# A change to a kernel

A Trainium2 kernel in raw Bass. Each change is traced through the code before it is run; then its result is given, and at the end why.

## The inputs

From the reference program:

~~~python
kernel_name = 'mk_xattn_ffn_d1_seqx_r2_6bf6b0'
~~~

The reference program's inputs, by name, type and shape:

~~~text
x: float32 [32, 512, 512]
ctx_1024: float32 [32, 512, 512]
L0_ffn_W_exp: float32 [512, 2048]
L0_ffn_b_exp: float32 [2048]
L0_ffn_up_weights: float32 [11, 1024, 2, 2]
L0_ffn_up_bias: float32 [2048]
L0_ffn_down_weights: float32 [11, 1024, 2, 2]
L0_ffn_W_con: float32 [2048, 512]
L0_ffn_b_con: float32 [512]
L0_ffn_down_bias: float32 [512]
~~~

## The kernel

This version passes the check below. Parts that the changes do not touch are left out, as marked.

~~~python
import concourse.bass as bass
from concourse import mybir
from contextlib import ExitStack
def xattn_ffn_program(nc, x_in, ctx_in, w_exp, b_exp, up_w, up_bias, down_w, w_con, b_con, down_bias, out):
    f32 = mybir.dt.float32
    f32r = mybir.dt.float32r
    i32 = mybir.dt.int32
    ALU = mybir.AluOpType
    ACT = mybir.ActivationFunctionType
    P = 128
    B, S, D = x_in.shape
    H = w_exp.shape[1]
    KD = D // P
    KH = H // P
# ... lines 15 to 17 left out
    E = P // KH
    R = P // E
    G = 4
    Q = 32
    J = 4
    T = B * S // (J * P)
    STEPS_PER_BATCH = S // (Q * J)
    DECAY = 0.9
# ... lines 26 to 44 left out
    GROUPS = ((0, 2), (6, 7), (2, 6))
    NG = len(GROUPS)
# ... lines 47 to 54 left out
    with es:
        def sb(name, shape, dt=f32, stack=es):
            return stack.enter_context(nc.sbuf_tensor(name, shape, dt))
        def sem(name):
            return es.enter_context(nc.semaphore(name))
# ... lines 60 to 64 left out
        HX = sb("HX", [P, 2, R, P], stack=fold)
# ... lines 66 to 93 left out
        raw = sb("raw", [P, 2, KD, J * P])
# ... lines 95 to 103 left out
        xs = [sb("x0", [P, 2 * J, D]), xs1]
        kv = sb("kv", [P, J, D])
        kvT = sb("kvT", [P, D // Q, Q])
        decay = sb("decay", [P, D])
        bias_row = sb("bias_row", [P, D])
        ident = sb("ident", [P, P])
        scr = sb("scr", [P, 8 * P])
        carry = sb("carry", [P, D // Q])
        keep = sb("keep", [P, T + 1], i32)
        st1 = sb("st1", [P, J, 6])
        mv1 = sb("mv1", [P, J, 2])
# ... lines 115 to 118 left out
        ve2 = sb("ve2", [P, J])
        rstd2 = sb("rstd2", [P, J])
        neg_half = sb("neg_half", [P, J])
# ... lines 122 to 127 stand in the diff
        bcol = scr[:, 384:384 + 2 * KH]
        yb = scr[:, 448:448 + KH]
        ybt = scr[:, 512:512 + 4 * PAIRS].rearrange("p (e m) -> p e m", e=4)
        high_half = scr[:, 640:640 + R * KH // 2]
        high_full = scr[:, 768:768 + R * KH]
        bias_tmp = kvT[:, :, :].rearrange("p b i -> p (b i)")
# ... lines 134 to 146 left out
        ps = [es.enter_context(nc.psum_tensor(f"ps{i}", [P, 512], f32)) for i in range(8)]
        ps_a, ps_b, ps_c, ps_yb = ps[0:4]
        ps_ya = ps[4:8]
        end_bank = (ps_yb, ps_a, ps_c, ps_b)
        ps_f = ps[5:8]
# ... lines 152 to 175 left out
        low_matrix_ready = sem("low_matrix_ready")
        high_matrix_ready = sem("high_matrix_ready")
# ... lines 178 to 188 left out
        bias_row_ready = sem("bias_row_ready")
# ... lines 190 to 201 left out
        w1_stored = [[sem(f"w1_stored{i}_{g}") for g in range(len(GROUPS))] for i in range(2)]
# ... lines 203 to 205 left out
        squared = sem("squared")
        kv_turned = sem("kv_turned")
        carry_added = sem("carry_added")
# ... lines 209 to 214 stand in the diff
        rstd1_ready = sem("rstd1_ready")
        gated = sem("gated")
        x1_ready = sem("x1_ready")
# ... lines 218 to 223 left out
        xn_turned = sem("xn_turned")
        first_moved = [sem("first_xTa_moved"), sem("first_xTb_moved")]
        xT_moved = [sem("xTa_moved"), sem("xTb_moved")]
# ... lines 227 to 240 left out
        def wait(eng, semaphore, value):
            if isinstance(value, int) and value <= 0:
                return
            eng.wait_ge(semaphore, value)
        block = es.enter_context(nc.Block())
        def supers(eng, body):
            body(0, 0, first=True, last=False)
            for u in range(1, U):
                body(u, u % 2, first=False, last=(u == U - 1))
# ... lines 250 to 259 stand in the diff
            who = "dve" if who == "split" else who
            kept_so_far[who] += 1
            kept_count.append((who, kept_so_far[who]))
# ... lines 263 to 265 left out
        def fold_at(kind, i):
            return [(a, b) for a, b, _ in FOLD].index((kind, i))
# ... lines 268 to 277 left out
        def low_part(dn, stage, lane):
            rows, off, n = src_place(stage)
            return low_parts[dn][lane:lane + rows, off:off + n].rearrange("q (b x) -> q b x", b=2)
        def low_whole(dn, stage):
            rows, off, n = src_place(stage)
            return low_src[dn][0:rows, off:off + n].rearrange("q (x b) -> q b x", b=2)
        def parts_zero(dn):
            first, last = src_place(PARTED[0])[1], sum(src_place(PARTED[-1])[1:])
# ... lines 286 to 291 stand in the diff
        UP_DONE = LOWS + HIGH
        ALL_DONE = 2 * UP_DONE
        def path_stage(eng, cur, prev, coef, stage):
            lanes, outer = coef.shape[0], coef.shape[1]
            return eng.tensor_tensor(out=cur.rearrange("p (o a l) -> p o a l", o=outer, a=2),
                                     in0=prev.rearrange("p (o l) -> p o l", o=outer).unsqueeze(2)
                                     .to_broadcast([lanes, outer, 2, 1 << stage]), in1=coef, op=ALU.mult)
# ... lines 299 to 305 left out
        def w1_columns(w, r):
            return w[:, :, :, r:P:R].rearrange("p k c e -> p c k e")
        Zd = Z[:, :, :].rearrange("p a b -> p (a b)").rearrange("p (c h) -> p c h", c=KD)
        def kept(kind, i, bank):
# ... lines 310 to 316 left out
            if kind == "turn_high":
                return HX[:, 1, 4 * i:4 * i + 4, :].rearrange("p a b -> p (a b)"), whole
            if kind == "high_dn":
                return Zd[:, :, i:H:R], whole.rearrange("p (c m) -> p c m", c=KD)
            if kind == "turn_low":
                return LX[:, 1, 4 * i:4 * i + 4, :].rearrange("p a b -> p (a b)"), whole
            assert kind == "back"
# ... lines 324 to 334 left out
        def w2_space_free(eng, i):
# ... lines 336 to 338 left out
            elif slot in W2_W1F:
                eng.wait_ge(w1_lo, NG * (W2_W1F[slot] % NP + 1))
            elif slot == W2_APART:
                eng.wait_ge(w1_lo, NG)
            elif slot == 5:
                eng.wait_ge(w1_lo, NG * (NP - 1))
            elif slot == 12:
                eng.wait_ge(w1_lo, NG * NP)
# ... lines 347 to 349 left out
        def w1_stage(n, g):
            m0, m1 = GROUPS[g]
            if n % 2:
                return w1r[:, m0:m1, :, :]
            pos, first = ((6, 0), (6, 2), (4, 0))[g]
            return xop[:, pos, :, :, :].rearrange("p v c n -> p (v c n)").rearrange("p (m a n) -> p m a n", m=4, a=2)\
                [:, first:first + m1 - m0, :, :]
# ... lines 357 to 365 left out
        def ctx_rows_of(h):
            return raw[:, 1, :, :] if h else kv[:, :, :]
# ... lines 368 to 374 left out
        def load_coefs(eng, weights, dn):
            eng.dma_start(low_rows[dn], weights[0:len(WHOLE)].rearrange("s (k n) a b -> k s (n a b)", k=KH))\
               .then_inc(low_loaded[dn], NX)
            for stage in range(len(WHOLE), LOWS):
                rows, off, n = src_place(stage)
# ... lines 380 to 386 left out
        def load_high(eng, weights, dn):
            for b in range(HIGH):
                rows, off, n = src_place(b)
                top = KH >> (b + 1)
                src = weights[LOW + b].rearrange("(i l e n) x y -> i e l (n x y)", i=top, e=E, n=R)
                dst = high_src[dn][0:rows, off:off + n].rearrange("q (l n) -> q l n", l=1 << b)
                for i in range(top):
                    eng.dma_start(dst[i * E:(i + 1) * E], src[i]).then_inc(high_loaded[dn], NX)
        def store_last_row(eng, j, groups):
            end = U - 1
            eng.wait_ge(yb_out, end * (NP * J) + ((NP - 1) * J + j + 1))
            for g in groups:
                eng.dma_start(out_rows[g, end * 2 + 1][:, j, :], xs[end % 2][Q * g:Q * g + Q, J + j, :])\
                  .then_inc(out_stored, NX)
        turned_out = kv[:, :, :].rearrange("p j d -> p (j d)").rearrange("p (c q n) -> p c q n", q=G, n=P)
        def move_xT(eng, h, q, moved):
            for g in range(G):
                eng.dma_start(raw[Q * q:Q * q + Q, h, :, g * P:(g + 1) * P],
                              turned_out[Q * g:Q * g + Q, :, q, :]).then_inc(moved, NX)
        @block.sync
        def _(sp):
            def load_tokens(dst, h, rows, t, loaded):
                for g in range(G):
                    sp.dma_start(dst[Q * g:Q * g + Q, J * h:J * h + J, :], rows[g, t]).then_inc(loaded, NX)
# ... lines 411 to 418 left out
            load_tokens(xs[0], 0, x_rows, 0, x_loaded[0])
            load_tokens(xs[0], 1, x_rows, 1, x_loaded[1])
# ... lines 421 to 427 left out
            for q in range(4):
                cols = slice(q * R * D // 4, (q + 1) * R * D // 4)
                sp.dma_start(flat(Z[:, :, :])[:, cols], up_src[:, cols]).then_inc(z_loaded[q], NX)
            load_tokens(raw[:, 1, :, :], 0, ctx_rows, 1, ctx_loaded[1])
            wcon_src = w_con.rearrange("(k e r) d -> (k e) (r d)", e=E, r=R)
            sp.wait_ge(coef_spread, spread_count(1, LOWS - 1))
            for part in range(2):
                cols = slice(part * R * D // 2, (part + 1) * R * D // 2)
# ... lines 436 to 445 left out
            def store_w1(n):
                p = W1_ORDER[n]
                for g, (m0, m1) in enumerate(GROUPS):
                    sp.wait_ge(w1_lo, NG * n + g + 1)
                    sp.dma_start(w1_dram[p * NM + m0:p * NM + m1].rearrange("m p n -> p m n"),
                                 w1_stage(n, g).rearrange("p m a n -> p m (a n)").bitcast(f32))\
                      .then_inc(w1_store_of(n, g)[0], NX)
            def store_w2(i):
                k = W2_ORDER[i]
                who, count = kept_count[fold_at("low_dn", i)]
                sp.wait_ge(fold_kept[who], count)
                to, src = w2_dram[k % NP, :, k // NP], w2_slot(i)
                if W2_USE[i][0] != W2_APART:
# ... lines 459 to 475 stand in the diff
            store_w1(7)
            for i in range(5):
                store_w2(i)
# ... lines 479 to 484 left out
            def store(u, par):
                for h in range(2):
# ... lines 487 to 490 left out
                    for g in range(G):
                        sp.dma_start(out_rows[g, u * 2 + h], xs[par][Q * g:Q * g + Q, J * h:J * h + J, :])\
                          .then_inc(out_stored, NX)
            def load_x(u, par):
                wait(sp, out_stored, (u - 1) * (2 * G * NX))
                for h in range(2):
                    load_tokens(xs[par], h, x_rows, u * 2 + h, x_loaded[h])
            def body(u, par, first, last):
                go = not last
                for p in range(NP):
                    if go and p == 0 and not first:
                        sp.wait_ge(xT_moved[1], moved_by(u))
                        load_tokens(kv, 0, ctx_rows, u * 2 + 2, ctx_loaded[0])
                    for m in range(NM):
# ... lines 505 to 511 left out
                        if first and p == 0 and m == 4:
                            sp.wait_ge(first_moved[1], FIRST_MOVES * NX)
                            sp.wait_ge(xT_moved[1], moved_by(u))
# ... lines 515 to 523 left out
                        if go and p == int(first) and m == (2 if first else NM - 1):
                            sp.wait_ge(xlo_ready, (u + 1) * NM)
                            load_tokens(raw[:, 1, :, :], 0, ctx_rows, u * 2 + 3, ctx_loaded[1])
# ... lines 527 to 533 left out
                        if go and p == 4 and m < G:
                            if m == 0:
                                sp.wait_ge(xlo_ready, (u + 1) * NM)
                                sp.wait_ge(xn_turned, (u + 1) * (2 * J) + J)
                            move_xT(sp, 0, m, xT_moved[0])
                    if go and p == NP - 2:
                        sp.wait_ge(xn_turned, (u + 1) * (2 * J) + 2 * J)
                        for q in range(G):
                            move_xT(sp, 1, q, xT_moved[1])
# ... lines 543 to 552 left out
        def _(pool):
            nc.gpsimd.memset(ident[:, :], 0.0).then_inc(ident_zero, 1)
# ... lines 555 to 558 left out
            def choose(a, stage):
                rows = (P // 2) >> stage
# ... lines 561 to 592 left out
            nc.gpsimd.tensor_tensor(out=bias_row[:, :], in0=bias_row[:, :], in1=bias_tmp, op=ALU.add)\
                .then_inc(bias_row_ready, 1)
            pool.wait_ge(fold_made, fold_at("low_up", KH - 1) + 1)
            nc.gpsimd.memset(top_parts[1].bitcast(f32), 0.0).then_inc(top_zeroed, 1)
            def high_matrix(dn):
# ... lines 598 to 601 left out
                nc.gpsimd.tensor_tensor(
                    out=HX[:, dn, :, :].rearrange("p r (k e) -> p r k e", e=E),
                    in0=high_full.rearrange("p (r k) -> p r k", r=R).unsqueeze(3).to_broadcast([P, R, KH, E]),
                    in1=same_e.unsqueeze(1).unsqueeze(1).to_broadcast([P, R, KH, E]), op=ALU.mult)\
                    .then_inc(high_matrix_ready, 1)
            def rstd_rows(t):
                pool.wait_ge(mean1_ready, t * J + J)
                nc.gpsimd.tensor_tensor(out=ve1[:, :], in0=mv1[:, :, 1], in1=eps[:, :], op=ALU.add).then_inc(eps1_added, 1)
# ... lines 610 to 612 left out
            def rstd_gated(t, js=range(J)):
                for j in js:
                    pool.wait_ge(mean2_ready, t * J + (j + 1))
                    nc.gpsimd.tensor_tensor(out=ve2[:, j:j + 1], in0=mv2[:, j, 1:2], in1=eps[:, j:j + 1], op=ALU.add)\
                        .then_inc(eps2_added, 1)
                    pool.wait_ge(eps2_added, t * J + (j + 1))
                    nc.gpsimd.tensor_tensor(out=rstd2[:, j:j + 1], in0=ve2[:, j:j + 1], in1=neg_half[:, j:j + 1],
                                            op=ALU.pow).then_inc(rstd2_ready, 1)
            def add_bias(t, h, x, js=range(J)):
                for j in js:
                    pool.wait_ge(xn_ready, t * J + (j + 1))
                    nc.gpsimd.tensor_tensor(out=x[:, J * h + j, :], in0=x[:, J * h + j, :], in1=bias_row[:, :],
                                            op=ALU.add).then_inc(bias_added, 1)
            def weight_sums(n):
# ... lines 627 to 631 left out
                wait(pool, w1_lo, (n - 1) * NG)
                nc.gpsimd.tensor_tensor(out=s1, in0=a21, in1=a22, op=ALU.add).then_inc(wsum_ready, 1)
# ... lines 634 to 638 left out
            def first_moves(h):
                pool.wait_ge(xn_turned, (h + 1) * J)
                move_xT(pool, h, 2, first_moved[h])
                move_xT(pool, h, 3, first_moved[h])
            pool.wait_ge(neg_ready, 2)
            rstd_rows(0)
            rstd_gated(0)
            rstd_rows(1)
            pool.wait_ge(xn_turned, J)
            high_matrix(1)
# ... lines 649 to 668 stand in the diff
            n = 0
            def step(ins):
                nonlocal n
                n += 1
                ins.then_inc(yb_step, 1)
            for bit in range(HIGH):
# ... lines 675 to 679 left out
                for e in range(4):
                    step(nc.gpsimd.tensor_tensor(out=tt[:, e], in0=v[:, :, e % 2, :], in1=c[:, :, :, e], op=ALU.mult))
                pool.wait_ge(yb_step, n)
                for o in range(2):
                    step(nc.gpsimd.tensor_tensor(out=v[:, :, o, :], in0=tt[:, 2 * o], in1=tt[:, 2 * o + 1], op=ALU.add))
            pool.wait_ge(yb_step, n)
            nc.gpsimd.tensor_tensor(out=gelu_bias[:, :], in0=yb, in1=bcol[:, KH:2 * KH], op=ALU.add)\
                .then_inc(gelu_bias_ready, 1)
            pool.wait_ge(m_done, NM)
            add_bias(0, 0, xs[0])
            def body(u, x):
                for h in range(2):
                    rstd_rows(u * 2 + h)
                    rstd_gated(u * 2 + h)
                    add_bias(u * 2 + h, h, x)
            for u in range(1, U):
                body(u, xs[u % 2])
            end = U - 1
            pool.wait_ge(ya_out, U * J)
            for g in range(G):
                pool.dma_start(out_rows[g, end * 2], xs[end % 2][Q * g:Q * g + Q, 0:J, :]).then_inc(last_stored, NX)
        @block.scalar
        def _(act):
# ... lines 703 to 706 left out
            def fold_step(kind, i):
                n = fold_at(kind, i)
                bank = ps_f[n % 3]
                if kind == "low_dn":
                    act.wait_ge(fold_made, n + 1)
                    w2_space_free(act, i)
                    act.activation(w2_slot(i)[:, 0, :], bank[:, :], ACT.Copy).then_inc(hi_split, 1)
                    if i % 2:
                        act.wait_ge(hi_taken, i // 2 + 1)
                        act.activation(w2_slot(i - 1)[:, 1, :], ps_f[(n - 1) % 3][:, :], ACT.Copy)\
                           .then_inc(fold_kept["act"], 1)
                elif FOLD[n][2] == "act":
                    act.wait_ge(fold_made, n + 1)
                    act.activation(*kept(kind, i, bank), ACT.Copy).then_inc(fold_kept["act"], 1)
            def square(u, h):
                act.wait_ge(ctx_loaded[h], (u + 1) * (G * NX))
                act.activation(ctx_rows_of(h), ctx_rows_of(h), ACT.Square).then_inc(squared, 1)
            def coefs_hi(dn, stage):
                act.wait_ge(low_loaded[dn], LOW_LOADS * NX)
                act.wait_ge(parts_zeroed[dn], 1)
                act.activation(low_part(dn, stage, 0), low_whole(dn, stage), ACT.Copy).then_inc(coef_hi, 1)
            def weights_hi(n, groups=range(NG)):
                if n == 0:
                    act.wait_ge(bias_low, 1)
                    wait_kept(act, "high_up", R - 1)
                if n == 1:
                    act.wait_ge(top_spread, 2 * TOPS)
                for g in groups:
                    if g == 2:
                        act.wait_ge(wsum_ready, 4 * n + 4)
                    stored, count = w1_store_of(n, g)
                    wait(act, stored, count * NX)
                    act.activation(w1_stage(n, g)[:, :, 0, :], w1_group(n, g), ACT.Copy).then_inc(w1_hi, 1)
            def tokens_hi(u, m, first):
                if not first:
                    act.wait_ge(m_done, u * PER + (m + 1 - NM))
                if first and m == 0:
                    act.wait_ge(first_moved[0], FIRST_MOVES * NX)
                if m in (0, 1):
                    act.wait_ge(xT_moved[0], moved_by(u))
                elif m == 5:
                    if first:
                        act.wait_ge(first_moved[1], FIRST_MOVES * NX)
                    act.wait_ge(xT_moved[1], moved_by(u))
# ... lines 751 to 756 stand in the diff
                act.activation(top_part(dn, 0), top_whole(dn), ACT.Copy).then_inc(coef_hi, 1)
            act.wait_ge(ident_ready, 1)
            act.activation(scr[:, 1016:1024], ident[:, 0:8], ACT.Gelu)
# ... lines 760 to 767 left out
                        coefs_hi(1, stage)
                fold_step("WT", k)
            for k in range(KH):
# ... lines 771 to 776 stand in the diff
            act.wait_ge(path_product, UP_DONE)
            act.wait_ge(mask_ready, 1)
            for e in range(E):
                last = act.activation(HX[:, 0, :, :].rearrange("p r (k e) -> p r k e", e=E)[:, :, :, e],
                                      high_full.rearrange("p (r k) -> p r k", r=R), ACT.Copy, scale=same_e[:, e:e + 1])
            last.then_inc(high_matrix_ready, 1)
            for r in range(R):
                fold_step("high_up", r)
                if r == 6:
                    square(0, 1)
                    act.wait_ge(coef_spread, ALL_DONE)
                    act.activation(neg_ident[:, :], ident[:, :], ACT.Copy, scale=-1.0).then_inc(neg_ident_ready, 1)
# ... lines 789 to 810 stand in the diff
                fold_step("back", k)
            weights_hi(5)
            for k in range(4, 10):
                fold_step("back", k)
            weights_hi(6)
            for k in range(10, KH):
                fold_step("back", k)
# ... lines 818 to 823 left out
            weights_hi(7)
# ... lines 825 to 834 left out
            def body(u, par, first, last):
                def copy(p, i, bank, m):
                    act.wait_ge(m_done, u * PER + (p * NM + m + 1))
                    act.activation(st[:, i, :], bank[:, :], ACT.Copy).then_inc(copied, 1)
# ... lines 839 to 848 left out
                def round_g(p, q, n):
# ... lines 850 to 852 left out
                    act.activation(ghi[:, p % 2, q, :], g32[:, q, :], ACT.Copy).then_inc(ghi_ready, 1)
# ... lines 854 to 918 left out
        def _(dve):
            nc.vector.memset(HX[0:Q, 0, 0:12, :], 0.0).then_inc(sel_zero, 1)
            nc.vector.memset(sel[:, :, :, :], 0.0).then_inc(sel_zero, 1)
            nc.vector.memset(decay[:, :], DECAY).then_inc(const_base, 1)
            nc.vector.memset(keep[:, :], -1).then_inc(const_base, 1)
            nc.vector.memset(carry[:, :], 0.0).then_inc(carry_saved, 1)
# ... lines 925 to 927 left out
            nc.vector.memset(decay[:, :].rearrange("p (b i) -> p b i", i=Q)[:, :, 0:1], 0.0).then_inc(const_ready, 1)
            nc.vector.memset(keep[:, STEPS_PER_BATCH - 1:T:STEPS_PER_BATCH], 0).then_inc(const_ready, 1)
# ... lines 930 to 939 left out
            def path_products(dn, first, stages, places, full, spare, outer):
                prev = None
                for stage in range(stages):
# ... lines 943 to 946 left out
                    if prev is None:
                        last = nc.vector.tensor_copy(cur.rearrange("p (o a l) -> p o a l", o=outer, a=2),
                                                     spread_view(ps[bank][:, col:col + n], first, stage, outer))
                    else:
# ... lines 951 to 953 left out
                        for c in range(banks):
                            coef = spread_view(ps[bank + c][:, col:col + m], first, stage, outer // banks)
# ... lines 956 to 967 left out
            def coefs_lo(dn, stages=PARTED):
                for stage in stages:
                    i = stage - PARTED[0]
                    dve.wait_ge(coef_hi, dn * PARTS + i + 1)
                    nc.vector.tensor_tensor(out=low_part(dn, stage, Q), in0=low_whole(dn, stage),
                                            in1=low_part(dn, stage, 0).bitcast(f32), op=ALU.subtract)\
                        .then_inc(coef_lo, 1)
            def top_lo(dn):
                dve.wait_ge(coef_hi, dn * PARTS + PARTS)
                nc.vector.tensor_tensor(out=top_part(dn, Q), in0=top_whole(dn), in1=top_part(dn, 0).bitcast(f32),
                                        op=ALU.subtract).then_inc(coef_lo, 1)
            def low_products(dn):
                if dn:
                    dve.wait_ge(low_matrix_ready, 1)
                path_products(dn, 0, LOWS, LOW_PLACE, half[:, :], flat(LX[:, dn, :, :]), KH)
            def top_products(dn):
                dve.wait_ge(path_product, spreads(dn, LOWS - 1))
                for c, bank in enumerate(TOP_PLACE[dn]):
                    dve.wait_ge(top_spread, dn * TOPS + c + 1)
                    last = path_stage(nc.vector, flat(LX[:, dn, 4 * c:4 * c + 4, :]), half[:, 2 * c * P:2 * (c + 1) * P],
                                      spread_view(ps[bank][:, :], 0, LOW - 1, KH // 4), LOW - 1)
                last.then_inc(low_matrix_ready, 1)
            def high_products(dn):
                if dn:
                    dve.wait_ge(high_matrix_ready, 1)
                path_products(dn, LOWS, HIGH, HIGH_PLACE, high_full, high_half, R)
            def fold_step(kind, i):
                n = fold_at(kind, i)
                bank = ps_f[n % 3]
                if kind == "low_dn":
                    if i % 2 == 0:
                        return
                    dve.wait_ge(hi_split, i + 1)
                    nc.vector.tensor_tensor(out=w2_slot(i)[:, 1, :], in0=bank[:, :], in1=w2_slot(i)[:, 0, :].bitcast(f32),
                                            op=ALU.subtract).then_inc(fold_kept["dve"], 1)
# ... lines 1003 to 1019 stand in the diff
                    wait(dve, xn_turned, t * J)
                nc.vector.transpose(kvT[:, :, :].rearrange("p b i -> p (b i)"), rows).then_inc(kv_turned, 1)
                dve.wait_ge(kv_turned, n + 1)
                dve.wait_ge(carry_saved, n + 1)
                nc.vector.scalar_tensor_tensor(out=kvT[:, :, 0], in0=carry[:, :], scalar=DECAY, in1=kvT[:, :, 0],
                                               op0=ALU.mult, op1=ALU.add).then_inc(carry_added, 1)
                dve.wait_ge(carry_added, n + 1)
                flat = kvT[:, :, :].rearrange("p b i -> p (b i)")
                nc.vector.tensor_tensor_scan(out=flat, data0=decay[:, :], data1=flat, initial=0.0,
                                             op0=ALU.mult, op1=ALU.add).then_inc(scanned, 1)
                dve.wait_ge(scanned, n + 1)
                if j < J - 1:
                    nc.vector.tensor_copy(carry[:, :], kvT[:, :, Q - 1]).then_inc(carry_saved, 1)
                else:
# ... lines 1034 to 1039 stand in the diff
                for j in range(J):
                    nc.vector.bn_aggr(mv1[:, j, :], st1[:, j, :]).then_inc(mean1_ready, 1)
            def stats1(u, h, x, js, means=True):
                t = u * 2 + h
# ... lines 1044 to 1049 left out
            def gate(t, h, x, j):
                n = t * J + j
                c = J * h + j
# ... lines 1053 to 1061 stand in the diff
                                               in1=x[:, c, :], op0=ALU.mult, op1=ALU.add).then_inc(x1_ready, 1)
                dve.wait_ge(x1_ready, n + 1)
                nc.vector.bn_stats(st2[:, j, :], x[:, c, :]).then_inc(stats2_done, 1)
                dve.wait_ge(stats2_done, n + 1)
                nc.vector.memset(wait_pad[:, j:j + 1], 0.0)
                nc.vector.bn_aggr(mv2[:, j, :], st2[:, j, :]).then_inc(mean2_ready, 1)
            def normalise(u, h, x, j, first=False):
                t = u * 2 + h
                n = t * J + j
                dve.wait_ge(rstd2_ready, n + 1)
                dve.wait_ge(mean2_ready, n + 1)
                xn = kvT[:, :, :].rearrange("p b i -> p (b i)")
# ... lines 1074 to 1080 stand in the diff
                        dve.wait_ge(xT_moved[0], moved_by(u))
                nc.vector.tensor_scalar(xn, x[:, J * h + j, :], mv2[:, j, 0:1], rstd2[:, j:j + 1],
                                        ALU.subtract, ALU.mult).then_inc(xn_ready, 1)
                if j == 0:
                    dve.wait_ge(x1_ready, t * J + J)
                dve.wait_ge(xn_ready, n + 1)
                nc.vector.transpose(turned[:, :, j, :], xn).then_inc(xn_turned, 1)
# ... lines 1088 to 1091 left out
            def token_sum(u, i, first=False):
                r11, r12 = raw[:, 0, 0:2, :], raw[:, 1, 0:2, :]
                r21, r22 = raw[:, 0, 2:4, :], raw[:, 1, 2:4, :]
                if i == 0:
                    if first:
                        dve.wait_ge(first_moved[1], FIRST_MOVES * NX)
                    dve.wait_ge(xT_moved[1], moved_by(u))
# ... lines 1099 to 1109 left out
            nc.vector.tensor_copy(sel_parts[0:Q], part_choice[0:Q]).then_inc(sel_rounded, 1)
            lane_rows(0)
            nc.vector.tensor_copy(sel_parts[Q:2 * Q], part_choice[0:Q]).then_inc(sel_rounded, 1)
            coefs_lo(0)
            dve.wait_ge(top_sel_ready, 2)
            for lane in (0, Q):
                nc.vector.tensor_copy(top_sel[lane:lane + Q], top_choice[0:Q]).then_inc(top_sel_ready, 1)
# ... lines 1117 to 1122 left out
            dve.wait_ge(bias_row_ready, 1)
            for j in range(J):
                scan_chunk(0, 0, j)
            stats1(0, 0, xs[0], range(J))
            high_products(0)
            dve.wait_ge(mean1_ready, J)
            stats1(0, 1, xs[0], range(J), means=False)
            for j in range(J):
                gate(0, 0, xs[0], j)
            means1(1)
            top_lo(1)
            low_products(1)
# ... lines 1135 to 1160 stand in the diff
            tokens_lo(0, 1)
            for k in range(2, 4):
                fold_step("low_dn", k)
            weights_lo(7)
# ... lines 1165 to 1178 left out
            def finish_a(u, x, j):
# ... lines 1180 to 1182 left out
                nc.vector.tensor_tensor(out=x[:, j, :], in0=ps_ya[j][:, :], in1=x[:, j, :], op=ALU.add)\
                    .then_inc(ya_out, 1)
            def add_b(u, p, x, j):
# ... lines 1186 to 1190 left out
                nc.vector.tensor_tensor(out=x[:, J + j, :], in0=ps_yb[:, :], in1=x[:, J + j, :], op=ALU.add)\
                    .then_inc(yb_out, 1)
            def body(u, par, first, last):
                x, nxt = xs[par], xs[1 - par]
# ... lines 1195 to 1199 left out
                def block_sum(p, n, bank, i, m):
# ... lines 1201 to 1205 left out
                    nc.vector.tensor_tensor(out=by_chunk(g32[:, q, :]), in0=by_token(bank[:, :]),
                                            in1=by_token(st[:, i, :]), op=ALU.add).then_inc(h_ready, 1)
# ... lines 1208 to 1337 left out
        def _(pe):
            pe.wait_ge(ident_ready, 1)
            def spread(dn):
                def stage_spread(src, place, stage, choice, order):
                    rows, off, n = src_place(stage)
# ... lines 1343 to 1356 left out
                def parted_spread(place, stage):
                    rows, off, n = src_place(stage)
# ... lines 1359 to 1366 left out
                def top(cs):
                    pe.wait_ge(top_sel_ready, 4)
                    pe.wait_ge(coef_lo, dn * PARTS + PARTS)
                    for c in cs:
# ... lines 1371 to 1374 left out
                        for bit in range(2):
                            last = nc.tensor.matmul(ps[TOP_PLACE[dn][c]][:, :], top_sel[:, c, bit, :],
# ... lines 1377 to 1403 left out
            def fold_step(kind, i):
                n = fold_at(kind, i)
                bank = ps_f[n % 3]
                if n >= 3:
                    who, count = kept_count[n - 3]
                    pe.wait_ge(fold_kept[who], count)
                if kind == "low_up":
                    nc.tensor.matmul(bank[:, :], LX[:, 0, i, :], WT[:, i, :], start=True, stop=True)\
                        .then_inc(fold_made, 1)
                    return
                if kind == "low_dn":
                    k = W2_ORDER[i]
                    wait_kept(pe, "back", k)
                    nc.tensor.matmul(bank[:, :], LX[:, 1, k, :], wcon[:, k, :], start=True, stop=True)\
                        .then_inc(fold_made, 1)
                    if i % 2:
                        pe.wait_ge(neg_ident_ready, 1)
                        pe.wait_ge(hi_split, i)
                        nc.tensor.matmul(ps_f[(n - 1) % 3][:, :], neg_ident[:, :], w2_slot(i - 1)[:, 0, :],
                                         start=False, stop=True, skip_group_check=True).then_inc(hi_taken, 1)
                    return
                for c in range(4):
                    o = bank[:, c * P:(c + 1) * P]
                    block_c = slice(c * P, (c + 1) * P)
                    if kind == "WT":
                        last = nc.tensor.transpose(o, wexp[:, c, i * P:(i + 1) * P], ident[:, :])
                    elif kind == "high_up":
                        last = nc.tensor.matmul(o, Z[:, i, block_c], HX[:, 0, i, :], start=True, stop=True)
                    elif kind == "turn_high":
                        last = nc.tensor.transpose(o, HX[:, 1, 4 * i + c, :], ident[:, :])
                    elif kind == "high_dn":
                        last = nc.tensor.matmul(o, wcon[:, i, block_c], HX[:, 1, i, :], start=True, stop=True)
                    elif kind == "turn_low":
                        last = nc.tensor.transpose(o, LX[:, 1, 4 * i + c, :], ident[:, :])
# ... lines 1438 to 1443 stand in the diff
                if k == KH // 2:
                    spread_low(range(LOWS))
                if k % 4 == 0:
# ... lines 1447 to 1453 left out
            pe.wait_ge(low_matrix_ready, 1)
# ... lines 1455 to 1460 left out
            pe.wait_ge(high_matrix_ready, 1)
            for r in range(R):
# ... lines 1463 to 1468 left out
                    spread_top_dn((0, 1, 2, 3))
                if r == 11:
                    pe.wait_ge(path_product, ALL_DONE)
# ... lines 1472 to 1484 stand in the diff
                wait_kept(pe, "turn_high", r // 4)
                fold_step("high_dn", r)
            pe.wait_ge(low_matrix_ready, 2)
# ... lines 1488 to 1490 left out
            wait_kept(pe, "high_dn", R - 2)
            wait_kept(pe, "high_dn", R - 1)
            for k in range(KH):
                fold_step("back", k)
            wait_kept(pe, "turn_low", KH // 4 - 1)
            def product(u, p, m, first):
# ... lines 1497 to 1500 left out
                if first and n < NM:
                    pe.wait_ge(w1_lo, NG * (NP - 1) + [m0 <= m < m1 for m0, m1 in GROUPS].index(True) + 1)
# ... lines 1503 to 1519 left out
                for i, (w, v, c) in enumerate(terms):
# ... lines 1521 to 1524 left out
            def down_a(u, p, part, first):
# ... lines 1526 to 1530 left out
                if part == 0:
                    wait(pe, w2_loaded[p % 2], (u * (NP // 2) + p // 2) * NX)
# ... lines 1533 to 1537 left out
                for j in js:
                    for i, (g, w) in enumerate(terms_of):
# ... lines 1540 to 1543 left out
            def down_b(u, p, j, first):
# ... lines 1545 to 1548 left out
                for kk in range(2):
                    q = (2, 1)[kk]
                    for i, (g, w) in enumerate(terms_of):
# ... lines 1552 to 1633 left out
~~~

## The check

Each version is built for the chip and then run in the instruction-level simulator with its race detector on. The run must end, and the outputs must be finite and agree with the reference within bounds. A version can fail by a data race, a semaphore race, a deadlock, NaN or inf, wrong values, a read of memory that it has not written, or a refusal by the build. The simulator fills memory that was never written with NaN and refuses most reads of bytes that still belong to an earlier tile.

## Change 1, to the kernel above

~~~diff
--- before.py
+++ after.py
@@ -122,6 +122,9 @@
         wait_pad = sb("wait_pad", [P, J + 1])
         eps = sb("eps", [P, J])
         gelu_bias = sb("gelu_bias", [P, KH])
+        step_rows = sb("step_rows", [P, P])
+        carry_rows = sb("carry_rows", [P, P])
+        assert STEPS_PER_BATCH > 1
         hc_up = scr[:, 0:HIGH * PAIRS * 4].rearrange("p (s m e) -> p s m e", s=HIGH, m=PAIRS)
         same_e = scr[:, 128:128 + E]
         bias_rows = scr[0:2 * KH, 256:256 + P]
@@ -209,6 +212,10 @@
         scanned = sem("scanned")
         carry_saved = sem("carry_saved")
         gate_turned = sem("gate_turned")
+        steps_ready = sem("steps_ready")
+        carry_picked = sem("carry_picked")
+        step_made = sem("step_made")
+        step_kept = sem("step_kept")
         stats1_done = sem("stats1_done")
         mean1_ready = sem("mean1_ready")
         eps1_added = sem("eps1_added")
@@ -250,10 +257,10 @@
         FOLD = [("WT", k, "dve" if k in (1, 3) else "act") for k in range(KH)]
         FOLD += [("low_up", k, "act") for k in range(KH)]
         FOLD += [("high_up", r, "act") for r in range(R)]
-        FOLD += [("turn_high", q, "act") for q in range(R // 4)]
+        FOLD += [("turn_high", q, "dve") for q in range(R // 4)]
         FOLD += [("high_dn", r, "act") for r in range(R)]
         FOLD += [("turn_low", q, "act") for q in range(KH // 4)]
-        FOLD += [("back", k, "act") for k in range(KH)]
+        FOLD += [("back", k, "dve" if k % 2 else "act") for k in range(KH)]
         FOLD += [("low_dn", k, "split" if k % 2 else "act") for k in range(KH)]
         kept_count, kept_so_far = [], {"act": 0, "dve": 0}
         for _, _, who in FOLD:
@@ -286,6 +293,9 @@
             return low_parts[dn][:, first:last].bitcast(f32)
         def spreads(dn, stage):
             return dn * (LOWS + HIGH) + stage + 1
+        carried_rows = raw[:, 0, 0, :]
+        def chunk(t, j):
+            return t * J + j - (J if t > 1 else 0)
         SPREAD_ORDER = (list(range(LOWS + HIGH)), [*range(PARTED[0]), *range(LOWS, LOWS + HIGH), *PARTED])
         def spread_count(dn, stage):
             return dn * (LOWS + HIGH) + SPREAD_ORDER[dn].index(stage) + 1
@@ -459,17 +469,20 @@
                     to, src = to.rearrange("p a d -> p (a d)"), src.rearrange("p a d -> p (a d)")
                 sp.dma_start(to, src.bitcast(f32)).then_inc(w2_stored[W2_USE[i][0]], NX)
             sp.wait_ge(xn_turned, J)
+            sp.wait_ge(step_made, 1)
             move_xT(sp, 0, 0, xT_moved[0])
             move_xT(sp, 0, 1, xT_moved[0])
+            move_xT(sp, 0, 2, first_moved[0])
+            move_xT(sp, 0, 3, first_moved[0])
             store_w1(0)
             store_w1(1)
             store_w1(2)
+            sp.wait_ge(xn_turned, 2 * J)
+            move_xT(sp, 1, 0, xT_moved[1])
+            move_xT(sp, 1, 1, xT_moved[1])
             store_w1(3)
             store_w1(4)
             store_w1(5)
-            sp.wait_ge(xn_turned, 2 * J)
-            move_xT(sp, 1, 0, xT_moved[1])
-            move_xT(sp, 1, 1, xT_moved[1])
             sp.wait_ge(w1_stored[0][0], NX)
             load_w1(RING - 1, RING - 1)
             store_w1(6)
@@ -649,20 +662,18 @@
             wait_kept(pool, "high_up", R - 1)
             pool.wait_ge(low_matrix_ready, 2)
             weight_sums(0)
+            rstd_gated(1, (0, 1))
             weight_sums(1)
-            first_moves(0)
             weight_sums(2)
+            rstd_gated(1, (2, 3))
             weight_sums(3)
-            rstd_gated(1, (0,))
+            first_moves(1)
             weight_sums(4)
-            rstd_gated(1, (1, 2))
             weight_sums(5)
-            rstd_gated(1, (3,))
+            pool.wait_ge(bias_row_ready, 1)
+            add_bias(1, 1, xs[0], (0, 1))
             weight_sums(6)
             weight_sums(7)
-            pool.wait_ge(bias_row_ready, 1)
-            add_bias(1, 1, xs[0], (0, 1))
-            first_moves(1)
             add_bias(1, 1, xs[0], (2, 3))
             pool.wait_ge(coef_loaded, NX)
             pool.wait_ge(yb_kept, 1)
@@ -751,6 +762,9 @@
                 else:
                     act.wait_ge(xsum_ready, u * 4 + {3: 1, 4: 2, 2: 3, 6: 4}[m])
                 act.activation(xop[:, XPOS[m], 0, :, :], x_source(m), ACT.Copy).then_inc(xhi_ready, 1)
+            def keep_step(j):
+                act.wait_ge(step_made, j + 1)
+                act.activation(ctx_rows_of(1)[:, j, :], ps[j][:, :], ACT.Copy).then_inc(step_kept, 1)
             def top_hi(dn):
                 act.wait_ge(top_loaded[dn], NX)
                 act.wait_ge(top_zeroed, dn + 1)
@@ -771,6 +785,8 @@
                 fold_step("low_up", k)
                 if k == 1:
                     square(0, 0)
+            act.wait_ge(gate_turned, J)
+            act.activation(carried_rows, ctx_rows_of(0)[:, J - 1, :], ACT.Copy).then_inc(step_kept, 1)
             top_hi(1)
             act.dma_start(hc_up, up_w[LOW:LOW + HIGH].rearrange("s (m p) a b -> p s m (a b)", p=P))\
                .then_inc(coef_loaded, NX)
@@ -789,22 +805,25 @@
                 if r == 13:
                     act.wait_ge(bcol_turned, 1)
                     act.activation(bcol, ps[4][:, 256:256 + 2 * KH], ACT.Copy).then_inc(bcol_kept, 1)
-            for q in range(R // 4):
-                fold_step("turn_high", q)
-            weights_hi(0)
-            for r in range(3):
-                fold_step("high_dn", r)
+                if r in (R - 3, R - 2):
+                    keep_step(r - R + 3)
+            weights_hi(0, (0, 1))
+            keep_step(2)
+            weights_hi(0, (2,))
             act.activation(yb, ps[4][:, 256:256 + KH], ACT.Copy).then_inc(yb_kept, 1)
+            keep_step(3)
             weights_hi(1)
-            for r in range(3, 8):
+            for r in range(6):
                 fold_step("high_dn", r)
             weights_hi(2)
-            for r in range(8, 12):
+            for r in range(6, 10):
                 fold_step("high_dn", r)
             weights_hi(3)
-            for r in range(12, R):
+            for r in range(10, 13):
                 fold_step("high_dn", r)
             weights_hi(4)
+            for r in range(13, R):
+                fold_step("high_dn", r)
             for q in range(KH // 4):
                 fold_step("turn_low", q)
             for k in range(4):
@@ -1003,17 +1022,19 @@
                 elif FOLD[n][2] == "dve":
                     dve.wait_ge(fold_made, n + 1)
                     nc.vector.tensor_copy(*kept(kind, i, bank)).then_inc(fold_kept["dve"], 1)
-            def weights_lo(n):
-                for g, (m0, m1) in enumerate(GROUPS):
+            def weights_lo(n, groups=range(NG)):
+                for g in groups:
                     dve.wait_ge(w1_hi, NG * n + g + 1)
                     nc.vector.tensor_tensor(out=w1_stage(n, g)[:, :, 1, :], in0=w1_group(n, g),
                                             in1=w1_stage(n, g)[:, :, 0, :].bitcast(f32), op=ALU.subtract).then_inc(w1_lo, 1)
             turned = kv[:, :, :].rearrange("p j d -> p (j d)").rearrange("p (b j i) -> p b j i", j=J, i=Q)
             def scan_chunk(t, h, j):
-                n = t * J + j
+                n = chunk(t, j)
                 rows = ctx_rows_of(h)[:, j, :]
                 if j == 0:
                     dve.wait_ge(squared, t + 1)
+                    if t == 2:
+                        dve.wait_ge(carry_picked, 4)
                 if j:
                     dve.wait_ge(gate_turned, n)
                 else:
@@ -1034,6 +1055,24 @@
                     nc.vector.tensor_scalar(carry[:, :].bitcast(i32), kvT[:, :, Q - 1].bitcast(i32),
                                             keep[:, bass.ds(t, 1)], None, ALU.bitwise_and).then_inc(carry_saved, 1)
                 nc.vector.transpose(rows, flat).then_inc(gate_turned, 1)
+            def step_matrices():
+                nc.vector.tensor_tensor_scan(out=step_rows[:, :], data0=decay[:, 0:P], data1=ident[:, :], initial=0.0,
+                                             op0=ALU.mult, op1=ALU.add).then_inc(steps_ready, 1)
+                nc.vector.memset(carry_rows[:, :], 0.0).then_inc(carry_picked, 1)
+                dve.wait_ge(carry_picked, 1)
+                nc.vector.tensor_scalar(carry_rows[:, 0:P:Q], ident[:, Q - 1:P:Q], DECAY, None, ALU.mult)\
+                    .then_inc(carry_picked, 1)
+                dve.wait_ge(carry_picked, 2)
+                nc.vector.tensor_tensor_scan(out=carry_rows[:, :], data0=decay[:, 0:P], data1=carry_rows[:, :], initial=0.0,
+                                             op0=ALU.mult, op1=ALU.add).then_inc(steps_ready, 1)
+            def save_carry(t):
+                dve.wait_ge(step_kept, J + 1)
+                dve.wait_ge(x1_ready, t * J + J)
+                nc.vector.transpose(kvT[:, :, :].rearrange("p b i -> p (b i)"), ctx_rows_of(1)[:, J - 1, :])\
+                    .then_inc(carry_picked, 1)
+                dve.wait_ge(carry_picked, 3)
+                nc.vector.tensor_scalar(carry[:, :].bitcast(i32), kvT[:, :, Q - 1].bitcast(i32),
+                                        keep[:, bass.ds(t, 1)], None, ALU.bitwise_and).then_inc(carry_picked, 1)
             def means1(t):
                 dve.wait_ge(stats1_done, t * J + J)
                 nc.vector.memset(wait_pad[:, J:J + 1], 0.0)
@@ -1053,9 +1092,18 @@
                 rows = ctx_rows_of(h)[:, j, :]
                 if j == 0:
                     dve.wait_ge(rstd1_ready, t + 1)
-                    dve.wait_ge(gate_turned, t * J + J)
+                    if t != 1:
+                        dve.wait_ge(gate_turned, chunk(t, J))
                     dve.wait_ge(mean1_ready, t * J + J)
-                nc.vector.scalar_tensor_tensor(out=rows, in0=x[:, c, :], scalar=mv1[:, j, 0:1], in1=rows,
+                if t == 0 and j == J - 1:
+                    dve.wait_ge(step_kept, 1)
+                scan = rows
+                if t == 1:
+                    dve.wait_ge(step_made, j + 1)
+                    dve.wait_ge(xn_turned, J)
+                    wait(dve, x1_ready, n)
+                    scan, rows = ps[j][:, :], kvT[:, :, :].rearrange("p b i -> p (b i)")
+                nc.vector.scalar_tensor_tensor(out=rows, in0=x[:, c, :], scalar=mv1[:, j, 0:1], in1=scan,
                                                op0=ALU.subtract, op1=ALU.mult).then_inc(gated, 1)
                 dve.wait_ge(gated, n + 1)
                 nc.vector.scalar_tensor_tensor(out=x[:, c, :], in0=rows, scalar=rstd1[:, j:j + 1],
@@ -1074,7 +1122,11 @@
                 if j:
                     dve.wait_ge(xn_turned, n)
                 else:
-                    dve.wait_ge(gate_turned, t * J + J)
+                    if t == 1:
+                        dve.wait_ge(x1_ready, t * J + J)
+                        dve.wait_ge(carry_picked, 4)
+                    else:
+                        dve.wait_ge(gate_turned, chunk(t, J))
                     if h:
                         if first:
                             dve.wait_ge(first_moved[0], FIRST_MOVES * NX)
@@ -1135,26 +1187,35 @@
             high_products(1)
             for j in range(J):
                 normalise(0, 0, xs[0], j)
+            step_matrices()
             top_products(1)
-            scan_chunk(1, 1, 0)
-            scan_chunk(1, 1, 1)
-            scan_chunk(1, 1, 2)
-            weights_lo(0)
+            gate(1, 1, xs[0], 0)
+            gate(1, 1, xs[0], 1)
+            for q in range(2):
+                fold_step("turn_high", q)
+            weights_lo(0, (0, 1))
+            gate(1, 1, xs[0], 2)
+            for q in range(2, R // 4):
+                fold_step("turn_high", q)
+            weights_lo(0, (2,))
+            gate(1, 1, xs[0], 3)
+            save_carry(1)
             weights_lo(1)
-            scan_chunk(1, 1, 3)
-            gate(1, 1, xs[0], 0)
-            weights_lo(2)
-            gate(1, 1, xs[0], 1)
-            gate(1, 1, xs[0], 2)
-            weights_lo(3)
-            gate(1, 1, xs[0], 3)
-            weights_lo(4)
             normalise(0, 1, xs[0], 0, first=True)
             normalise(0, 1, xs[0], 1, first=True)
-            weights_lo(5)
+            weights_lo(2)
             normalise(0, 1, xs[0], 2, first=True)
             normalise(0, 1, xs[0], 3, first=True)
+            weights_lo(3)
+            weights_lo(4)
+            for k in range(4):
+                fold_step("back", k)
+            weights_lo(5)
+            for k in range(4, 10):
+                fold_step("back", k)
             weights_lo(6)
+            for k in range(10, KH):
+                fold_step("back", k)
             tokens_lo(0, 0)
             for k in range(2):
                 fold_step("low_dn", k)
@@ -1438,6 +1499,16 @@
                     elif kind == "back":
                         last = nc.tensor.transpose(o, Zd[:, c, i * P:(i + 1) * P], ident[:, :])
                 last.then_inc(fold_made, 1)
+            def scan_step(j):
+                if j == 0:
+                    pe.wait_ge(low_matrix_ready, 2)
+                    pe.wait_ge(steps_ready, 2)
+                    pe.wait_ge(squared, 2)
+                rows = ctx_rows_of(1)
+                nc.tensor.matmul(ps[j][:, :], step_rows[:, :], rows[:, j, :], start=True, stop=False)
+                pe.wait_ge(step_kept, j + 1)
+                nc.tensor.matmul(ps[j][:, :], carry_rows[:, :], rows[:, j - 1, :] if j else carried_rows,
+                                 start=False, stop=True).then_inc(step_made, 1)
             spread_low, spread_high, spread_top = spread(0)
             spread_low_dn, spread_high_dn, spread_top_dn = spread(1)
             for k in range(KH):
@@ -1472,13 +1543,19 @@
                     pe.wait_ge(bias_loaded, 4 * NX)
                     nc.tensor.transpose(ps[4][:, 256:256 + 2 * KH], bias_rows, ident[0:2 * KH, 0:2 * KH])\
                         .then_inc(bcol_turned, 1)
-            pe.wait_ge(high_matrix_ready, 2)
-            for q in range(R // 4):
-                fold_step("turn_high", q)
+                if r in (R - 3, R - 2):
+                    scan_step(r - R + 3)
             pe.wait_ge(bcol_kept, 1)
             for k in range(KH):
                 last = nc.tensor.matmul(ps[4][:, 256 + k:257 + k], LX[:, 0, k, :], bcol[:, k:k + 1], start=True, stop=True)
             last.then_inc(bias_low, 1)
+            pe.wait_ge(high_matrix_ready, 2)
+            for q in range(2):
+                fold_step("turn_high", q)
+            scan_step(2)
+            for q in range(2, R // 4):
+                fold_step("turn_high", q)
+            scan_step(3)
             for r in range(R):
                 if r % (R // 2) == 0:
                     pe.wait_ge(wcon_loaded[r // (R // 2)], NX)
~~~

### Trace

**1. The hunks, in order.**
- Two [P, P] f32 buffers, `step_rows` and `carry_rows`, and an assert that `STEPS_PER_BATCH > 1`.
- Semaphores `steps_ready`, `carry_picked`, `step_made`, `step_kept`.
- `FOLD`: turn_high goes to DVE, odd back steps go to DVE.
- `carried_rows = raw[:, 0, 0, :]`, and `chunk(t, j)`, which drops J counts when t > 1.
- SP: waits `step_made` 1, takes the h=0 moves 2 and 3, and moves h=1 earlier.
- Pool: reorders `rstd_gated(1)`, `first_moves(1)` and `add_bias(1, 1)`, and drops `first_moves(0)`.
- ACT: `keep_step`, the `carried_rows` copy, reordered weights and folds.
- DVE: `step_matrices`, `save_carry`, a gate for t=1 that reads `ps[j]`, and new normalise waits; `scan_chunk(1, ...)` is removed.
- PE: `scan_step`, in banks `ps[0..3]`; turn_high comes after the bias matmuls.

**2. Do the matrices compute the same scan?** `decay` is 0.9, and 0 at multiples of 32. A scan over `ident` row k gives `step_rows[k, m] = 0.9^(m-k)` for m ≥ k in the same 32-block, else 0. Used as the transposed operand, out[m] sums 0.9^(m-k)·rows[k], the recurrence inside group g. `carry_rows[:, 0:P:Q]` takes `ident[:, Q-1:P:Q]` times 0.9, so row 32g+31 feeds column 32g; the second scan spreads it as 0.9^(i+1). That equals the old `carry * DECAY` seed. The carry into t=1 is unmasked, and the assert keeps `keep[:, 0]` at -1. The values agree.

**3. Is each operand written first?** `steps_ready` 2 covers both matrices. The memset, the column write and the in-place scan are separated by `carry_picked` 1 and 2. Squares in `raw[:, 1]` are covered by `squared` 2. `carried_rows` is written by ACT after `gate_turned` J=4, and `gate(0, 0, ., 3)`, which overwrites `kv[:, 3]`, waits `step_kept` 1. Shapes are 128×128 by 128×512 f32, one bank each, output in PSUM: legal. Any alias of `raw[:, 0]` would be in lines left out.

**4. `step_kept` and `step_made` counts.** ACT's carried copy gives 1; `keep_step(0..3)` gives 2 to 5. `scan_step(0)` waits 1, `scan_step(1)` waits 2, `scan_step(3)` waits 4. `step_made` is 1 after j=0 and 4 after j=3; `keep_step(j)` waits j+1. `keep_step(0)` overwrites `raw[:, 1, 0]` only after both matmuls of j=0, so the raw square has been used. `save_carry` waits `step_kept` 5. One engine increments each semaphore.

**5. Are banks 0 to 3 free at r = R-3?** `pe.wait_ge(low_matrix_ready, 2)` follows the last `top_products(1)` read. Low and high products are earlier on DVE, which is a strict FIFO. Banks 5 to 7 serve the folds and bank 4 the bias.

**6. Does PE at r=R-3 stall for ever?** The group sizes and `range(10, KH)` fit R = KH = 16. DVE reaches `step_matrices` after `normalise(0, 0)` and `high_products(1)`, neither needing a later high_up. ACT's new `gate_turned` wait precedes `top_hi(1)`; DVE's four scans there need `squared` 1, given at low_up k=1, and `bias_row_ready`, whose Pool producer precedes the low_up `fold_made` wait. No printed edge runs back.

**7. The turn_high loop.** PE issues q=0, 1, `scan_step(2)`, q=2, 3, `scan_step(3)`. `scan_step(2)` needs `keep_step(1)`, at ACT's r=14. q=3 needs DVE's q=0, which needs `gate(1, 1, ., 1)`, that is `step_made` 2. `scan_step(3)` needs `keep_step(2)`, after `weights_hi(0, (0, 1))`, which needs `bias_low`, already issued by PE. DVE's q=2, 3 follow `gate` 2, on `step_made` 3. The chain advances.

**8. Pool, ACT, DVE and SP over the weights.** `weight_sums(2)` waits `w1_lo` 3, from `weights_lo(0)`, which needs wsum 4 only. `rstd_gated(1, (2, 3))` needs gates 2 and 3, ahead of normalise 2 and 3. `first_moves(1)` waits `xn_turned` 8; DVE needs only sums 0 to 2 by then. `weights_hi(5)` reuses a stage stored by `store_w1(3)`, after the same `xn_turned` 8. `add_bias(1, 1, ., (0, 1))` waits `xn_ready` 5 and 6, before which normalise has read x. No cycle.

**9. Moves and overwrites.** SP's h=0 moves wait `step_made` 1, so `carried_rows` has been read. Moves 2 and 3 give `first_moved[0]` the increments that the removed `first_moves(0)` gave. Moves of h=1 overwrite `raw[:, 1]` after `xn_turned` 8; `normalise(0, 1, ., 0)` waits `carry_picked` 4, behind `step_kept` 5. kvT in gate t=1 is guarded by `xn_turned` J and `x1_ready` n, then by `x1_ready` 8.

**10. Later counts.** chunk(2, 0) = 4 and chunk(2, 4) = 8, matching `gate_turned`, `kv_turned` and `scanned` without t=1. `carry_saved` is 5 after t=0, and t=2 waits 5 plus `carry_picked` 4. `keep[:, 1]` masks the saved carry.

**11. Two readers of one bank.** `act.activation(ctx_rows_of(1)[:, j, :], ps[j][:, :], ...)` and gate's `in1=scan` both start on `step_made` j+1; is anything between them? Nothing orders them. The page "PSUM — Partial Sum Buffer" in the Trainium skill says that two engines in one bank and quadrant collide on silicon, reads against reads included. No value is overwritten: both only read, and PE's next write to `ps[j]` is behind both. The check is a simulator with a race detector; the skill does not say whether that detector counts two reads as a bank conflict.

**12. Split ownership of back.** `wait_kept(pe, "back", k)` waits for the engine that keeps that k. turn_high is waited for by `r // 4`. Both stay correct.

**13. Weighing.** Values, counts, lifetimes and progress close on printed lines. The riskiest new access is DVE's read of `ps[j]` beside ACT's; its data order is closed by `dve.wait_ge(step_made, j + 1)`, while the shared bank is left unordered. The forecast is a narrow pass, with a reported bank conflict at j=0 as the main alternative.

Verdict before the run: it passes the check (chance of passing: 55 in 100).

### Result

The version failed with a data race.

~~~text
PsumBankConflict: PSUM bank conflict (core 0): DVE READ(ps0) and the earlier Activation READ(ps0) both use PSUM bank 0, partitions 0-31, and nothing orders them: the earlier instruction is Activation instruction #76 and engine DVE is only synchronized with Activation instructions through #71.
Prior Instruction I-4520 : ACT Activation wait:S[step_made]>=1 out=[dt.float32@raw_set+2048:[[4096, 128], [1, 512]]] in=[dt.float32@ps0_set:[[512, 128], [1, 512]], 0, 1, 0] func=ActivationFunctionType.Copy  update:S[step_kept]++1
Current Instruction I-8444 : DVE TensorScalarPtr wait:S[x1_ready]>=4 out=[dt.float32@kvT_set:[[512, 128], [1, 512]]] in=[dt.float32@x0_set+2048:[[4096, 128], [1, 512]], dt.float32@mv1_set:[[8, 128], [1, 1]], dt.float32@ps0_set:[[512, 128], [1, 512]]] op0=AluOpType.subtract reverse0=False op1=AluOpType.mult reverse1=False apply_transpose=False is_tensor_scalar_addr=False is_scalar_tensor_tensor=True is_tensor_tensor_scan=False negate_second_output=False  update:S[gated]++1
Prior Instruction Traceback:
  File
~~~

## Trying a fix

Step 11 names this fault: ACT instruction #76, `keep_step(0)`, and DVE's `gate(1, 1, xs[0], 0)` both read `ps0` after `step_made` 1. DVE knows ACT only through #71. The gate must wait for the copy, `step_kept` j + 2, at every j.

~~~diff
--- before.py
+++ after.py
@@ -1100,5 +1100,5 @@
                 scan = rows
                 if t == 1:
-                    dve.wait_ge(step_made, j + 1)
+                    dve.wait_ge(step_kept, j + 2)
                     dve.wait_ge(xn_turned, J)
                     wait(dve, x1_ready, n)
~~~

`carried_rows` gives `step_kept` 1, so `keep_step(j)` gives j + 2. That copy waited for `step_made` j + 1, so the matmuls stay ordered before the gate. Copies 0 and 1 need no t=1 gate; copy 2 needs only `bias_low`, and copy 3 needs turn_high and weight sums that precede gate 3. No cycle shows. The main risk is a second fault, hidden so far, in the moves or left-out aliases. Chance of passing: 77 in 100.

The patched version passed the check.

The run confirms that the new wait orders all four pairs of readers; the patched version was not run on a chip. It cures the fault. It gives up the overlap of ACT's copy and DVE's gate on a bank. In the forecast, "copy 2 needs only `bias_low`" is false: `keep_step(2)` also waits `step_made` 3. The wait `step_kept` J + 1 in `save_carry` now repeats gate 3's.

## Why change 1 failed

The deciding rule is on the PSUM page of the Trainium skill: two engines on one bank and quadrant must be ordered, reads against reads included. A shared wait on the producing matmul orders neither reader after the other. Before the change `scan_chunk(1, 1, j)` kept the t=1 scan in SBUF, so the gate read no bank. On a chip, overlapping reads can raise `PSUM_COLLISION`, status 1004, and return wrong data.

The trace in hindsight. Step 11 found the exact pair and wrote "Nothing orders them", then left open whether the check would count two reads. Step 13 turned that into a narrow pass. The cited PSUM page already makes read against read a hardware error, and that should have decided the case. Step 11's "No value is overwritten" was beside the point, since the page says that colliding readers mostly get wrong data. Step 8's "which needs wsum 4 only" holds for Pool's sums alone: `weights_hi(0)` also waits `bias_low`, and its group 2 stands behind `keep_step(2)`; this did not decide the run.

The failing run stopped at this conflict, so it did not test what the trace closed beyond it. The patched version, which differs only in this one wait, completed the check.

To carry over. When a change gives a PSUM bank a second reader on another engine, look for a wait, or a chain of waits, that puts one reader after the other: a shared wait on the producing matmul does not order them, and two reads of one bank and quadrant collide when they overlap.
